# A change to a kernel

A Trainium2 kernel in raw Bass. Each change is traced through the code before it is run; then its result is given, and at the end why.

## The inputs

From the reference program:

~~~python
kernel_name = 'mk_xattn_ffn_d1_seqx_r8_74f95d'
~~~

The reference program's inputs, by name, type and shape:

~~~text
x: float32 [4, 256, 256]
itok_BxS_13_99985: int32 [4, 256]
ctx_2048: float32 [4, 256, 256]
L0_ffn_router_w: float32 [16, 256]
L0_ffn_e_bias: float32 [16]
L0_ffn_gate_up_proj: float32 [16, 192, 256]
L0_ffn_down_proj: float32 [16, 256, 96]
L0_ffn_shared_gate_w: float32 [96, 256]
L0_ffn_shared_up_w: float32 [96, 256]
L0_ffn_shared_down_w: float32 [256, 96]
~~~

## The kernel

This version passes the check below. Parts that the changes do not touch are left out, as marked.

~~~python
from contextlib import ExitStack
import concourse.bass as bass
from concourse import mybir
F32 = mybir.dt.float32
F32R = mybir.dt.float32r
I32 = mybir.dt.int32
U8 = mybir.dt.uint8
BF16 = mybir.dt.bfloat16
ALU = mybir.AluOpType
ACT = mybir.ActivationFunctionType
AX = mybir.AxisListType
P = 128
TOKENS = 1024
D = 256
KC = D // P
HALF = 512
HALVES = TOKENS // HALF
TT = HALF // P
E1 = 4
VOCAB = 12500
PER_EXPERT = VOCAB // E1
EPS = 1e-5
E2 = 16
TOP = 4
I = 96
CH = E2 * I // P
ITEMS = CH + 1
RW = I
SHK = P + I
SH = KC * SHK
CW = 2 * KC * P
GU = SH + CH * CW
WARM_UP = 14
LAG = 2
SENTINEL = -3.0e38
MARK = 3.0e38
STAGE = 1024
SLOTS = 4
SPREADS = SLOTS * STAGE // HALF
RING = HALVES * KC
def weight_pieces():
    pieces = [("ctx", e * KC * D, KC * D) for e in range(E1)]
    pieces += [("gu", 0, SH)] + [("gu", c, STAGE) for c in range(SH, GU, STAGE)]
    pieces += [("wd0", 0, D)] + [("wd", c, STAGE) for c in range(0, CH * D, STAGE)]
    return pieces
def build(nc, x_d, xt_d, ids_d, ctx_d, bias_d, gu_d, wd0_d, wd_d, consts_d, out_d):
    pieces = weight_pieces()
    last_piece = {what: n for n, (what, _, _) in enumerate(pieces)}
    with ExitStack() as ctx:
        def sb(name, shape, dt=F32):
            return ctx.enter_context(nc.sbuf_tensor(name, shape, dt))
        def sem(name):
            return ctx.enter_context(nc.semaphore(name))
        x = sb("x", [P, HALVES * TT, D])
        xt = sb("xt", [P, KC, TOKENS])
# ... lines 56 to 60 left out
        wd_hi = sb("wd_hi", [P, ITEMS, D], F32R)
        wd_lo = sb("wd_lo", [P, ITEMS, D], F32R)
# ... lines 63 to 66 left out
        stats = sb("stats", [P, TT, 6])
        meanvar = sb("meanvar", [P, TT, 2])
        vareps = sb("vareps", [P, TT])
        rstd = sb("rstd", [P, TT])
        power = sb("power", [P, TT])
        xn = sb("xn", [P, TT, D])
# ... lines 73 to 76 left out
        hid = sb("hid", [P, 2, HALF])
        h_hi = sb("h_hi", [P, RING + 1, HALF], F32R)
        h_lo = sb("h_lo", [P, RING + 1, HALF], F32R)
# ... lines 80 to 92 left out
        bank = [ctx.enter_context(nc.psum_tensor(f"bank{n}", [P, HALF], F32)) for n in range(8)]
        work = bank[0:4]
        side = bank[4:6]
        acc = bank[6:8]
# ... lines 97 to 100 left out
        out_written = sem("out_written")
        w_hi, w_lo = sem("w_hi"), sem("w_lo")
        consts, warm_set = sem("consts"), sem("warm_set")
        dstep = sem("dstep")
        varied, powered, normed = sem("varied"), sem("powered"), sem("normed")
        side_done = sem("side_done")
        xhi_done, xlo_done = sem("xhi_done"), sem("xlo_done")
        z_done, z_first, z_silu, h1_done = sem("z_done"), sem("z_first"), sem("z_silu"), sem("h1_done")
        z_picked = sem("z_picked")
        x1_done, x_copied = sem("x1_done"), sem("x_copied")
        rw_done, logits_done, scored, combined, combt_done = sem("rw_done"), sem("logits_done"), sem("scored"), sem("combined"), sem("combt_done")
        gate_done, up_done, silu_done, prod_done = sem("gate_done"), sem("up_done"), sem("silu_done"), sem("prod_done")
        hid_done, hhi_done, hlo_done, down_done = sem("hid_done"), sem("hhi_done"), sem("hlo_done"), sem("down_done")
        acc_done, out_ready = sem("acc_done"), sem("out_ready")
        side_order = [("n1", 0, 0, 4), ("n1", 0, 1, 5), ("n1", 1, 0, 4), ("n1", 1, 1, 5),
                      ("x1", 0, 0, 4), ("x1", 0, 1, 5), ("n2", 0, 0, 4), ("n2", 0, 1, 5),
                      ("router", 0, 0, 5), ("combt", 0, 0, 5),
                      ("x1", 1, 0, 4), ("x1", 1, 1, 5), ("n2", 1, 0, 4), ("n2", 1, 1, 5),
                      ("router", 1, 0, 5), ("combt", 1, 0, 5)]
        side_at = {u[:3]: n for n, u in enumerate(side_order)}
        def wait_side_read(eng, b, n):
            before = [u for u in side_order[:n] if u[3] == b]
            if not before:
                return
            what, h, k, _ = before[-1]
            if what in ("n1", "n2"):
                count = (HALVES * KC if what == "n2" else 0) + h * KC + k + 1
                eng.wait_ge(xhi_done, count)
                eng.wait_ge(xlo_done, count)
            elif what == "x1":
                eng.wait_ge(x_copied, h * KC + k + 1)
            elif what == "router":
                eng.wait_ge(scored, h + 1)
            else:
                eng.wait_ge(combt_done, h + 1)
        def side_bank(what, h, c):
            return bank[side_order[side_at[what, h, c]][3]]
        def widths(c):
            return I if c == 0 else P
        def gu_cols(c, k, up):
            if c == 0:
                at = k * SHK + up * P
                return slice(at, at + I)
            at = SH + (c - 1) * CW + (k * 2 + up) * P
            return slice(at, at + P)
        def parts_of_chunk(c):
            at = (c - 1) * P
            return [(max(e * I, at) - at, min((e + 1) * I, at + P) - at, e)
                    for e in range(at // I, (at + P - 1) // I + 1)]
        def gu_piece(c):
            return last_piece["ctx"] + 1 + (0 if c == 0 else 1 + (c - 1) * CW // STAGE)
        def wd_piece(c):
            return last_piece["wd0"] + (0 if c == 0 else 1 + (c - 1) * D // STAGE)
        mixes = [(1, 0, 0), (1, 0, 1), (1, 1, 0), (2, 0, 0), (2, 0, 1), (1, 1, 1), (2, 1, 0), (2, 1, 1)]
        mixed = {mix: n for n, mix in enumerate(mixes)}
        def wait_mixed(eng, n):
            layer, h, m = mixes[n]
            eng.wait_ge(h1_done if layer == 1 else x1_done, h * KC + m + 1)
        early = 8
        items = [(0, c) for c in range(early + 1)] + [(1, 0)]
        items += [(0, c) for c in range(early + 1, ITEMS)] + [(1, c) for c in range(1, ITEMS)]
        N = len(items)
        place = {item: g for g, item in enumerate(items)}
# ... lines 164 to 168 left out
        slot = {g: n % RING for n, g in enumerate(ring)} | {place[1, 0]: RING}
        former = {g: ring[n - RING] for n, g in enumerate(ring) if n >= RING}
        def routed(g):
            return sum(c > 0 for _, c in items[:g + 1])
        def wait_down(eng, g):
            h, c = items[g]
            if c == ITEMS - 1:
                eng.wait_ge(acc_done, (h + 1) * KC)
            else:
                eng.wait_ge(down_done, downs.index(g) + 1 - h)
        def gate_bank(g):
            return acc[0] if g == 0 else work[2 * ((g + 1) % 2)]
        def up_bank(g):
            return acc[1] if g == 0 else work[2 * ((g + 1) % 2) + 1]
# ... lines 183 to 199 left out
        def _(sp):
            def load_piece(n):
                if n >= SLOTS:
                    sp.wait_ge(w_hi, n - SLOTS + 1)
                    sp.wait_ge(w_lo, n - SLOTS + 1)
                dram, st, _, _ = piece_aps(n)
                sp.dma_start(st, dram).then_inc(slot_in[n % SLOTS], 16)
            sp.dma_start(x[:, 0:TT // 2], x_d[:, 0:TT // 2]).then_inc(x_in[0], 16)
            sp.dma_start(x[:, TT // 2:TT], x_d[:, TT // 2:TT]).then_inc(x_in[1], 16)
            load_piece(0)
            sp.dma_start(consts_sb[:], consts_d).then_inc(consts_in, 16)
            for n in range(1, SLOTS):
                load_piece(n)
            sp.dma_start(x[:, TT:], x_d[:, TT:]).then_inc(x_in[2], 16)
            sp.dma_start(ids[:], ids_d.partition_broadcast(P)).then_inc(ids_in, 16)
            for n in range(SLOTS, len(pieces)):
                load_piece(n)
                if n == 6:
                    sp.dma_start(xt[:], xt_d).then_inc(xt_in, 16)
                    sp.dma_start(bias[:], bias_d.partition_broadcast(P)).then_inc(bias_in, 16)
            def spread_combine_weights(h, c):
                n = h * CH + c - 1
                if c == 1:
                    sp.wait_ge(combt_done, h + 1)
                if n == 0:
                    sp.wait_ge(w_hi, len(pieces))
                    sp.wait_ge(w_lo, len(pieces))
                if n >= SPREADS:
                    sp.wait_ge(prod_done, n - SPREADS + 1)
                for first, last, e in parts_of_chunk(c):
                    sp.dma_start(spread[first:last, n % SPREADS],
                                 combt[e:e + 1, h].unsqueeze(1).to_broadcast([1, last - first, HALF])).then_inc(spread_in[n % SPREADS], 16)
            def write_output(h):
                for k in range(KC):
                    sp.wait_ge(out_ready, h * KC + k + 1)
                    sp.dma_start(out_d[:, k, h * HALF:(h + 1) * HALF],
                                 xt[:, k, h * HALF:(h + 1) * HALF]).then_inc(out_written, 16)
            for h in range(HALVES):
                for c in range(1, ITEMS):
                    spread_combine_weights(h, c)
                    if (h, c) == (1, SPREADS):
                        write_output(0)
            write_output(1)
            sp.wait_ge(out_written, 16 * HALVES * KC)
        @block.gpsimd
        def _(pool):
            nc.gpsimd.memset(warm[:], 0.0).then_inc(warm_set, 1)
            nc.gpsimd.memset(power[:], -0.5).then_inc(consts, 1)
            nc.gpsimd.memset(biased[:, :, E2:], SENTINEL).then_inc(consts, 1)
            pool.wait_ge(consts, 2)
            def low_part(n):
                pool.wait_ge(w_hi, n + 1)
                pool.wait_ge(slot_in[n % SLOTS], 16 * (n // SLOTS + 1))
                _, st, hi, lo = piece_aps(n)
                nc.gpsimd.tensor_tensor(lo, st, hi.bitcast(F32), ALU.subtract).then_inc(w_lo, 1)
            def rstd_of(n, cols=slice(0, TT)):
                pool.wait_ge(varied, n + 1)
                if n >= 2:
                    pool.wait_ge(normed, TT * (n - 1))
                nc.gpsimd.tensor_tensor(rstd[:, cols], vareps[:, cols], power[:, cols], ALU.pow).then_inc(powered, 1)
            rstd_of(0, slice(0, TT // 2))
            rstd_of(1, slice(TT // 2, TT))
            for n in range(E1):
                low_part(n)
            rstd_of(2)
            for n in range(E1, len(pieces)):
                if n == last_piece["wd"] - 1:
                    rstd_of(3)
                low_part(n)
            rstd_of(4)
        @block.scalar
        def _(act):
            def high_part(n):
                act.wait_ge(slot_in[n % SLOTS], 16 * (n // SLOTS + 1))
                _, st, hi, _ = piece_aps(n)
                nc.scalar.activation(hi, st, ACT.Copy).then_inc(w_hi, 1)
            def x_high(what, h, k):
                act.wait_ge(side_done, side_at[what, h, k] + 1)
                if what == "n2":
                    act.wait_ge(z_done, (mixed[1, h, KC - 1] + 1) * E1)
                nc.scalar.activation(xn_hi[:, h, k], side_bank(what, h, k)[:], ACT.Copy).then_inc(xhi_done, 1)
            def first_z(n):
                act.wait_ge(z_done, n * E1 + 1)
                if n >= 2:
                    wait_mixed(act, n - 2)
                nc.scalar.activation(prod[:, n % 2], work[0][:], ACT.Copy).then_inc(z_first, 1)
            def silu_z(n):
                act.wait_ge(z_picked, (n + 1) * (E1 - 1))
                if n >= 2:
                    wait_mixed(act, max(k for k in range(n) if mixes[k][0] == 1 and k % 2 == n % 2))
                nc.scalar.activation(act_sb[:, n % 2], prod[:, n % 2], ACT.Silu).then_inc(z_silu, 1)
            def copy_x1(h, k):
                act.wait_ge(side_done, side_at["x1", h, k] + 1)
                act.wait_ge(normed, TT * (h + 1))
                t = h * TT + k * (TT // KC)
                nc.scalar.activation(x[:, t:t + TT // KC].rearrange("p t d -> p (t d)"), side_bank("x1", h, k)[:],
                                     ACT.Copy).then_inc(x_copied, 1)
            def score(h):
                act.wait_ge(side_done, side_at["router", h, 0] + 1)
                if h:
                    act.wait_ge(combined, h)
                nc.scalar.activation(scores[:].rearrange("p t e -> p (t e)"),
                                     side_bank("router", h, 0)[:, 0:TT * E2], ACT.Sigmoid).then_inc(scored, 1)
            def combine_rows(h):
                act.wait_ge(side_done, side_at["combt", h, 0] + 1)
                nc.scalar.activation(combt[:, h], side_bank("combt", h, 0)[0:E2, :], ACT.Copy).then_inc(combt_done, 1)
            def router_logits(h):
                act.wait_ge(gate_done, place[h, 0] + 1)
                if h:
                    act.wait_ge(side_done, side_at["router", h - 1, 0] + 1)
                nc.scalar.activation(logits[RW:, :], gate_bank(place[h, 0])[RW:, :], ACT.Copy).then_inc(logits_done, 1)
            def silu_gate(g):
                w = widths(items[g][1])
                act.wait_ge(gate_done, g + 1)
                if g >= 2:
                    act.wait_ge(hid_done, g - 1)
                else:
                    act.wait_ge(h1_done, HALVES * KC)
                nc.scalar.activation(act_sb[0:w, g % 2], gate_bank(g)[0:w, :], ACT.Silu).then_inc(silu_done, 1)
            def hid_high(g):
                w = widths(items[g][1])
                act.wait_ge(hid_done, g + 1)
                if g in former:
                    wait_down(act, former[g])
                elif g < RING:
                    act.wait_ge(z_done, (mixed[2, g // KC, KC - 1] + 1) * E1)
                nc.scalar.activation(h_hi[0:w, slot[g]], hid[0:w, g % 2], ACT.Copy).then_inc(hhi_done, 1)
# ... lines 327 to 351 left out
            high_part(12)
            high_part(13)
            first_z(5)
            copy_x1(0, 0)
            copy_x1(0, 1)
            high_part(14)
            silu_z(5)
            for n in range(15, len(pieces)):
# ... lines 360 to 366 left out
            hid_high(0)
            first_z(7)
            for g in range(1, N):
                if g == 3:
                    copy_x1(1, 0)
                    copy_x1(1, 1)
                if g == place[1, 0] - 1:
                    x_high("n2", 1, 0)
                    x_high("n2", 1, 1)
                if g == place[1, 0] + 2:
                    score(1)
                if g == place[1, 1] - 1:
                    combine_rows(1)
                if g == place[1, 0]:
                    router_logits(1)
                silu_gate(g)
                if g == 1:
                    combine_rows(0)
                hid_high(g)
        @block.vector
        def _(dve):
            steps = [0]
            def step(ins):
                steps[0] += 1
                ins.then_inc(dstep, 1)
                return steps[0]
            def tile_stats(h, t):
                step(nc.vector.bn_stats(stats[:, t], x[:, h * TT + t]))
            def layer_norm_vars(tiles=range(TT)):
                dve.wait_ge(dstep, steps[0])
                for t in tiles:
                    step(nc.vector.bn_aggr(meanvar[:, t], stats[:, t]))
                dve.wait_ge(dstep, steps[0])
                s = slice(tiles[0], tiles[-1] + 1)
                nc.vector.tensor_scalar(vareps[:, s], meanvar[:, s, 1], EPS, None, ALU.add).then_inc(varied, 1)
            def layer_norm_apply(n, h, tiles=range(TT)):
                dve.wait_ge(powered, n + 1)
                if n > 1:
                    what, hh = [("n1", 0), ("n1", 1), ("n2", 0)][n - 2]
                    dve.wait_ge(side_done, side_at[what, hh, 1] + 1)
                for t in tiles:
                    nc.vector.tensor_scalar(xn[:, t], x[:, h * TT + t], meanvar[:, t, 0:1], rstd[:, t:t + 1],
                                            ALU.subtract, ALU.mult).then_inc(normed, 1)
            def x_low(what, h, k):
                n = (HALVES * KC if what == "n2" else 0) + h * KC + k
                dve.wait_ge(xhi_done, n + 1)
                dve.wait_ge(side_done, side_at[what, h, k] + 1)
                nc.vector.tensor_tensor(xn_lo[:, h, k], side_bank(what, h, k)[:], xn_hi[:, h, k].bitcast(F32),
                                        ALU.subtract).then_inc(xlo_done, 1)
            def thresholds(h):
                dve.wait_ge(ids_in, 16)
                for e in range(1, E1):
                    last = step(nc.vector.tensor_scalar(beyond[:, e - 1, h * HALF:(h + 1) * HALF],
                                                        ids[:, h * HALF:(h + 1) * HALF],
                                                        float(e * PER_EXPERT), None, ALU.is_ge))
                return last
            def pick(n, masked, experts=range(1, E1)):
                h = mixes[n][1]
                dve.wait_ge(z_first, n + 1)
                dve.wait_ge(dstep, masked)
                for e in experts:
                    dve.wait_ge(z_done, n * E1 + e + 1)
                    if e > 1:
                        dve.wait_ge(z_picked, n * (E1 - 1) + e - 1)
                    nc.vector.copy_predicated(prod[:, n % 2], beyond[:, e - 1, h * HALF:(h + 1) * HALF],
                                              work[e][:]).then_inc(z_picked, 1)
            def hidden_1(n):
                _, h, m = mixes[n]
                b = h * KC + m
                dve.wait_ge(z_silu, b + 1)
                last = step(nc.vector.tensor_tensor(hid[:, b % 2], act_sb[:, n % 2], prod[:, n % 2], ALU.mult))
                dve.wait_ge(dstep, last)
                last = step(nc.vector.tensor_scalar(h_hi[:, b], hid[:, b % 2], 1.0, None, ALU.mult))
                dve.wait_ge(dstep, last)
                nc.vector.tensor_tensor(h_lo[:, b], hid[:, b % 2], h_hi[:, b].bitcast(F32),
                                        ALU.subtract).then_inc(h1_done, 1)
            def add_block_1(n):
                _, h, m = mixes[n]
                dve.wait_ge(xt_in, 16)
                dve.wait_ge(z_picked, (n + 1) * (E1 - 1))
                o = xt[:, m, h * HALF:(h + 1) * HALF]
                nc.vector.tensor_tensor(o, prod[:, n % 2], o, ALU.add).then_inc(x1_done, 1)
            def router_low_rows():
                n = gu_piece(0)
                dve.wait_ge(w_hi, n + 1)
                dve.wait_ge(w_lo, n + 1)
                hi, lo = (w[:, 0:SH].rearrange("p (k c) -> p k c", k=KC) for w in (gu_hi, gu_lo))
                nc.vector.tensor_copy(hi[:, :, RW + E2:RW + 2 * E2], lo[:, :, RW:RW + E2].bitcast(F32)).then_inc(rw_done, 1)
            def mark_best(h):
                dve.wait_ge(scored, h + 1)
                dve.wait_ge(consts, 2)
                dve.wait_ge(bias_in, 16)
                last = step(nc.vector.tensor_tensor(
                    biased[:, :, 0:E2], scores[:], bias[:].unsqueeze(1).to_broadcast([P, TT, E2]), ALU.add))
                dve.wait_ge(dstep, last)
                for t in range(TT):
                    last = step(nc.vector.max(best[:, t], biased[:, t, 0:E2]))
                dve.wait_ge(dstep, last)
                last = step(nc.vector.memset(best[:, :, TOP:], SENTINEL))
                dve.wait_ge(dstep, last)
# ... lines 467 to 469 left out
            def normalise_scores(h, marks):
                if h:
                    dve.wait_ge(side_done, side_at["combt", h - 1, 0] + 1)
                dve.wait_ge(dstep, marks)
                last = step(nc.vector.scalar_tensor_tensor(out=weight[:], in0=marked[:, :, 0:E2], scalar=MARK, in1=scores[:],
                                                           op0=ALU.is_equal, op1=ALU.mult))
                dve.wait_ge(dstep, last)
                last = step(nc.vector.tensor_reduce(wsum[:], weight[:], AX.X, ALU.add))
                dve.wait_ge(dstep, last)
                last = step(nc.vector.tensor_scalar(wsume[:], wsum[:], 1e-20, None, ALU.add))
                dve.wait_ge(dstep, last)
                last = step(nc.vector.reciprocal(winv[:], wsume[:]))
                dve.wait_ge(dstep, last)
                nc.vector.tensor_tensor(comb[:], weight[:], winv[:].unsqueeze(2).to_broadcast([P, TT, E2]),
                                        ALU.mult).then_inc(combined, 1)
            def product(g):
                if items[g][1] == 0:
                    return
                dve.wait_ge(silu_done, g + 1)
                n = routed(g) - 1
                dve.wait_ge(spread_in[n % SPREADS], 16 * sum(
                    len(parts_of_chunk(m % CH + 1)) for m in range(n % SPREADS, n + 1, SPREADS)))
                if g < 2:
                    dve.wait_ge(x1_done, HALVES * KC)
                nc.vector.tensor_tensor(prod[:, g % 2], act_sb[:, g % 2], spread[:, n % SPREADS], ALU.mult).then_inc(prod_done, 1)
            def hidden_2(g):
                w = widths(items[g][1])
                if items[g][1] == 0:
                    dve.wait_ge(silu_done, g + 1)
                else:
                    dve.wait_ge(prod_done, routed(g))
                dve.wait_ge(up_done, g + 1)
                if g >= 2:
                    dve.wait_ge(hhi_done, g - 1)
                src = (act_sb if items[g][1] == 0 else prod)[0:w, g % 2]
                nc.vector.tensor_tensor(hid[0:w, g % 2], src, up_bank(g)[0:w, :], ALU.mult).then_inc(hid_done, 1)
            def hid_low(g):
                w = widths(items[g][1])
                dve.wait_ge(hhi_done, g + 1)
                nc.vector.tensor_tensor(h_lo[0:w, slot[g]], hid[0:w, g % 2], h_hi[0:w, slot[g]].bitcast(F32),
                                        ALU.subtract).then_inc(hlo_done, 1)
            def output(h):
                for k in range(KC):
                    dve.wait_ge(acc_done, h * KC + k + 1)
                    o = xt[:, k, h * HALF:(h + 1) * HALF]
                    nc.vector.tensor_tensor(o, acc[k][:], o, ALU.add).then_inc(out_ready, 1)
            for n, tiles in enumerate((range(TT // 2), range(TT // 2, TT))):
                dve.wait_ge(x_in[n], 16)
                for t in tiles:
                    tile_stats(0, t)
                layer_norm_vars(tiles)
            for n, tiles in enumerate((range(TT // 2), range(TT // 2, TT))):
                layer_norm_apply(n, 0, tiles)
            x_low("n1", 0, 0)
            x_low("n1", 0, 1)
            dve.wait_ge(x_in[2], 16)
            for t in range(TT):
                tile_stats(1, t)
            layer_norm_vars()
            masked = [thresholds(0)]
            layer_norm_apply(2, 1)
            pick(0, masked[0])
            x_low("n1", 1, 0)
            x_low("n1", 1, 1)
# ... lines 534 to 540 left out
            for n in (3, 4):
                pick(n, masked[0])
                add_block_1(n)
            dve.wait_ge(x_copied, 1)
            tile_stats(0, 0)
            tile_stats(0, 1)
            dve.wait_ge(x_copied, 2)
            tile_stats(0, 2)
            tile_stats(0, 3)
            layer_norm_vars()
            pick(5, masked[1])
            layer_norm_apply(3, 0)
            hidden_1(5)
            x_low("n2", 0, 0)
            x_low("n2", 0, 1)
# ... lines 556 to 564 left out
            for g in range(1, N):
# ... lines 566 to 573 left out
                    output(0)
                hid_low(g)
                if g == 4:
                    dve.wait_ge(x_copied, 2 * KC)
                    for t in range(TT):
                        tile_stats(1, t)
                    layer_norm_vars()
                if g == 5:
                    layer_norm_apply(4, 1)
                if g == place[1, 0] + 2:
                    normalise_scores(1, marks)
            output(1)
        @block.tensor
        def _(pe):
            def side_wait(what, h, c):
                u = side_at[what, h, c]
                b = side_order[u][3]
                wait_side_read(pe, b, u)
                return bank[b]
            def split_product(out, lhs, rhs, first, last):
                for n, (a, b) in enumerate(((0, 0), (0, 1), (1, 0))):
                    ins = nc.tensor.matmul(out, lhs[a], rhs[b], start=(first and n == 0), stop=(last and n == 2))
                return ins
            def norm_transposes(what, n, h, k):
                pe.wait_ge(normed, TT * (n + 1))
                b = side_wait(what, h, k)
                for t in range(TT):
                    ins = nc.tensor.transpose(b[:, t * P:(t + 1) * P], xn[:, t, k * P:(k + 1) * P], consts_sb[:, 0:P])
                ins.then_inc(side_done, 1)
            def x1_transposes(h, pair):
                pe.wait_ge(x1_done, (h + 1) * KC)
                b = side_wait("x1", h, pair)
                for t in range(TT // KC):
                    at = h * HALF + (pair * (TT // KC) + t) * P
                    for k in range(KC):
                        ins = nc.tensor.transpose(b[:, t * D + k * P:t * D + (k + 1) * P], xt[:, k, at:at + P],
                                                  consts_sb[:, 0:P])
                ins.then_inc(side_done, 1)
            def mix(n, between=lambda: None, after=0):
                layer, h, m = mixes[n]
                f = slice(m * P, (m + 1) * P)
                if layer == 1:
                    parts = [(xn_hi[:, h, k], xn_lo[:, h, k]) for k in range(KC)]
                else:
                    parts = [(h_hi[:, h * KC + k], h_lo[:, h * KC + k]) for k in range(KC)]
                def operands(k, low):
                    if layer == 1:
                        pe.wait_ge(xlo_done if low else xhi_done, h * KC + k + 1)
                    else:
                        pe.wait_ge(h1_done, h * KC + k + 1)
                def bank_read(e):
                    if n > 0 and e == 0:
                        pe.wait_ge(z_first, n)
                    elif n > 0:
                        pe.wait_ge(z_picked, (n - 1) * (E1 - 1) + e)
                def term(e, k, a, b, start=False, stop=False):
                    return nc.tensor.matmul(work[e][:], (ctx_hi, ctx_lo)[a][:, e, k, f], parts[k][b], start=start, stop=stop)
                if layer == 2 and m == 0:
                    for k in range(KC):
                        operands(k, False)
                        for e in range(E1):
                            if k == 0:
                                bank_read(e)
                            term(e, k, 0, 0, start=(k == 0))
                            term(e, k, 0, 1)
                            ins = term(e, k, 1, 0, stop=(k == KC - 1))
                            if k == KC - 1:
                                ins.then_inc(z_done, 1)
                        if k == 0:
                            between()
                    return
                for e in range(E1):
                    if n == 0:
                        pe.wait_ge(w_hi, e + 1)
                        pe.wait_ge(w_lo, e + 1)
                    bank_read(e)
                    for i, (a, b) in enumerate(((0, 0), (1, 0), (0, 1))):
                        for k in range(KC):
                            if e == 0 and a == 0:
                                operands(k, b == 1)
                            ins = term(e, k, a, b, start=(i == 0 and k == 0), stop=(i == 2 and k == KC - 1))
                    ins.then_inc(z_done, 1)
                    if e == after:
                        between()
            def router(h):
                pe.wait_ge(logits_done, h + 1)
                b = side_wait("router", h, 0)
                for t in range(TT):
                    ins = nc.tensor.matmul(b[:, t * E2:(t + 1) * E2], logits[RW:, t * P:(t + 1) * P],
                                           consts_sb[RW:, P:], start=True, stop=True)
                ins.then_inc(side_done, 1)
            def combine_transposes(h):
                pe.wait_ge(combined, h + 1)
                b = side_wait("combt", h, 0)
                for t in range(TT):
                    ins = nc.tensor.transpose(b[0:E2, t * P:(t + 1) * P], comb[:, t], consts_sb[:, 0:P])
                ins.then_inc(side_done, 1)
            def gate_or_up(g, up):
                h, c = items[g]
                w = widths(c)
                if h == 0:
                    n = gu_piece(c)
                    pe.wait_ge(w_hi, n + 1)
                    pe.wait_ge(w_lo, n + 1)
                if c == 0:
                    pe.wait_ge(rw_done, 1)
                    pe.wait_ge(xhi_done, (HALVES + h + 1) * KC)
                    pe.wait_ge(xlo_done, (HALVES + h + 1) * KC)
                if g == 1 and not up:
                    pe.wait_ge(z_first, len(mixes))
                    pe.wait_ge(z_picked, len(mixes) * (E1 - 1) - 2)
                elif g == 2 and not up:
                    pe.wait_ge(z_picked, len(mixes) * (E1 - 1))
                elif g > 2 and up:
                    pe.wait_ge(hid_done, g - 1)
                elif g > 2:
                    pe.wait_ge(silu_done, g - 1)
                    if items[g - 2][1] == 0:
                        pe.wait_ge(logits_done, items[g - 2][0] + 1)
                out = (up_bank if up else gate_bank)(g)
                for k in range(KC):
                    cols = gu_cols(c, k, up)
                    wide = slice(cols.start, cols.start + P) if c == 0 and not up else cols
                    rows = wide.stop - wide.start
                    nc.tensor.matmul(out[0:rows, :], gu_hi[:, wide], xn_hi[:, h, k], start=(k == 0), stop=False)
                    nc.tensor.matmul(out[0:w, :], gu_lo[:, cols], xn_hi[:, h, k], start=False, stop=False)
                    ins = nc.tensor.matmul(out[0:rows, :], gu_hi[:, wide], xn_lo[:, h, k], start=False, stop=(k == KC - 1))
                ins.then_inc(up_done if up else gate_done, 1)
            def down(g):
                h, c = items[g]
                w = widths(c)
                if h == 0:
                    n = wd_piece(c)
                    pe.wait_ge(w_hi, n + 1)
                    pe.wait_ge(w_lo, n + 1)
                if g == 0:
                    pe.wait_ge(logits_done, 1)
                elif c == 0:
                    pe.wait_ge(out_ready, h * KC)
                pe.wait_ge(hlo_done, g + 1)
                for k in range(KC):
                    cols = slice(k * P, (k + 1) * P)
                    ins = split_product(acc[k][:], (wd_hi[0:w, c, cols], wd_lo[0:w, c, cols]),
                                        (h_hi[0:w, slot[g]], h_lo[0:w, slot[g]]), c == 0, c == ITEMS - 1)
                    if c == ITEMS - 1:
                        ins.then_inc(acc_done, 1)
                    elif k == KC - 1:
                        ins.then_inc(down_done, 1)
            pe.wait_ge(warm_set, 1)
            for _ in range(WARM_UP):
                nc.tensor.matmul(bank[7][:], warm[:, 0:P], warm[:], start=True, stop=True)
            pe.wait_ge(consts_in, 16)
            norm_transposes("n1", 0, 0, 0)
            norm_transposes("n1", 0, 0, 1)
            mix(0)
            mix(1, lambda: (norm_transposes("n1", 1, 1, 0), norm_transposes("n1", 1, 1, 1)))
            for n in range(2, 5):
                mix(n)
            mix(5, lambda: (x1_transposes(0, 0), x1_transposes(0, 1)), 1)
            mix(6, lambda: (norm_transposes("n2", 2, 0, 0), norm_transposes("n2", 2, 0, 1)))
            gate_or_up(0, False)
            gate_or_up(0, True)
            router(0)
            mix(7)
            for g in range(1, N):
# ... lines 739 to 747 left out
                    norm_transposes("n2", 3, 1, 1)
                if g == place[1, 0] + 1:
                    router(1)
                if g == place[1, 1] - 2:
                    combine_transposes(1)
                if g >= LAG and downs_at[g - LAG]:
                    for n in downs_at[g - LAG]:
                        down(n)
            for n in range(N - LAG, N):
                down(n)
def kernel(**inputs):
    import numpy as np
    import concourse.bacc as bacc
    from concourse.bass_utils import run_bass_kernel_spmd
    a = {k: np.asarray(v) for k, v in inputs.items()}
    gup, dp = a["L0_ffn_gate_up_proj"], a["L0_ffn_down_proj"]
    gate = gup[:, :I, :].reshape(E2 * I, D)
    up = gup[:, I:, :].reshape(E2 * I, D)
    def feature_major(*mats):
        return np.stack([m.T.reshape(KC, P, m.shape[0]).transpose(1, 0, 2) for m in mats], axis=2)
    router = a["L0_ffn_router_w"]
    shared = feature_major(np.concatenate([a["L0_ffn_shared_gate_w"], router, router, a["L0_ffn_shared_up_w"]]))
    routed = feature_major(gate, up).reshape(P, KC, 2, CH, P).transpose(0, 3, 1, 2, 4).reshape(P, CH * CW)
    ids = a["itok_BxS_13_99985"].reshape(TOKENS)
    arrays = {
        "x_d": a["x"].reshape(HALVES * TT, P, D).transpose(1, 0, 2),
        "xt_d": a["x"].reshape(TOKENS, KC, P).transpose(2, 1, 0),
        "ids_d": ids,
        "ctx_d": a["ctx_2048"].transpose(2, 0, 1).reshape(KC, P, E1, D).transpose(1, 2, 0, 3),
        "bias_d": a["L0_ffn_e_bias"],
        "gu_d": np.concatenate([shared.reshape(P, SH), routed], axis=1),
        "wd0_d": a["L0_ffn_shared_down_w"].T,
        "wd_d": dp.transpose(0, 2, 1).reshape(CH, P, D).transpose(1, 0, 2).reshape(P, CH * D),
        "consts_d": np.concatenate([np.eye(P), np.tile(np.eye(E2), (P // E2, 1))], axis=1).astype(np.float32),
    }
    arrays = {k: np.ascontiguousarray(v) for k, v in arrays.items()}
    nc = bacc.Bacc("TRN2", target_bir_lowering=False, num_devices=1)
    aps = [nc.dram_tensor(k, v.shape, mybir.dt.from_np(v.dtype), kind="ExternalInput").ap() for k, v in arrays.items()]
    out = nc.dram_tensor("out_d", (P, KC, TOKENS), F32, kind="ExternalOutput").ap()
    build(nc, *aps, out)
    r = run_bass_kernel_spmd(nc, [arrays], core_ids=[0])
    got = r.results[0]["out_d"]
    return np.ascontiguousarray(got.transpose(1, 0, 2).reshape(D, TOKENS).T).reshape(a["x"].shape)
~~~

## The check

Each version is built for the chip and then run in the instruction-level simulator with its race detector on. The run must end, and the outputs must be finite and agree with the reference within bounds. A version can fail by a data race, a semaphore race, a deadlock, NaN or inf, wrong values, a read of memory that it has not written, or a refusal by the build. The simulator fills memory that was never written with NaN and refuses most reads of bytes that still belong to an earlier tile.

## Change 1, to the kernel above

~~~diff
--- before.py
+++ after.py
@@ -106,14 +106,15 @@
         side_done = sem("side_done")
         xhi_done, xlo_done = sem("xhi_done"), sem("xlo_done")
         z_done, z_first, z_silu, h1_done = sem("z_done"), sem("z_first"), sem("z_silu"), sem("h1_done")
+        h1_high = sem("h1_high")
         z_picked = sem("z_picked")
-        x1_done, x_copied = sem("x1_done"), sem("x_copied")
+        x1_done = sem("x1_done")
         rw_done, logits_done, scored, combined, combt_done = sem("rw_done"), sem("logits_done"), sem("scored"), sem("combined"), sem("combt_done")
         gate_done, up_done, silu_done, prod_done = sem("gate_done"), sem("up_done"), sem("silu_done"), sem("prod_done")
         hid_done, hhi_done, hlo_done, down_done = sem("hid_done"), sem("hhi_done"), sem("hlo_done"), sem("down_done")
         acc_done, out_ready = sem("acc_done"), sem("out_ready")
         side_order = [("n1", 0, 0, 4), ("n1", 0, 1, 5), ("n1", 1, 0, 4), ("n1", 1, 1, 5),
-                      ("x1", 0, 0, 4), ("x1", 0, 1, 5), ("n2", 0, 0, 4), ("n2", 0, 1, 5),
+                      ("x1", 0, 0, 6), ("x1", 0, 1, 7), ("n2", 0, 0, 4), ("n2", 0, 1, 5),
                       ("router", 0, 0, 5), ("combt", 0, 0, 5),
                       ("x1", 1, 0, 4), ("x1", 1, 1, 5), ("n2", 1, 0, 4), ("n2", 1, 1, 5),
                       ("router", 1, 0, 5), ("combt", 1, 0, 5)]
@@ -128,7 +129,7 @@
                 eng.wait_ge(xhi_done, count)
                 eng.wait_ge(xlo_done, count)
             elif what == "x1":
-                eng.wait_ge(x_copied, h * KC + k + 1)
+                eng.wait_ge(normed, TT * (HALVES + h + 1))
             elif what == "router":
                 eng.wait_ge(scored, h + 1)
             else:
@@ -143,6 +144,10 @@
                 return slice(at, at + I)
             at = SH + (c - 1) * CW + (k * 2 + up) * P
             return slice(at, at + P)
+        def outs(h):
+            last = h == HALVES - 1
+            parts = [2 if last and k == KC - 1 else 1 for k in range(KC)]
+            return [(k, slice(n * HALF // parts[k], (n + 1) * HALF // parts[k])) for k in range(KC) for n in range(parts[k])]
         def parts_of_chunk(c):
             at = (c - 1) * P
             return [(max(e * I, at) - at, min((e + 1) * I, at + P) - at, e)
@@ -230,17 +235,17 @@
                     sp.dma_start(spread[first:last, n % SPREADS],
                                  combt[e:e + 1, h].unsqueeze(1).to_broadcast([1, last - first, HALF])).then_inc(spread_in[n % SPREADS], 16)
             def write_output(h):
-                for k in range(KC):
-                    sp.wait_ge(out_ready, h * KC + k + 1)
-                    sp.dma_start(out_d[:, k, h * HALF:(h + 1) * HALF],
-                                 xt[:, k, h * HALF:(h + 1) * HALF]).then_inc(out_written, 16)
+                for n, (k, t) in enumerate(outs(h)):
+                    sp.wait_ge(out_ready, h * KC + n + 1)
+                    s = slice(h * HALF + t.start, h * HALF + t.stop)
+                    sp.dma_start(out_d[:, k, s], xt[:, k, s]).then_inc(out_written, 16)
             for h in range(HALVES):
                 for c in range(1, ITEMS):
                     spread_combine_weights(h, c)
                     if (h, c) == (1, SPREADS):
                         write_output(0)
             write_output(1)
-            sp.wait_ge(out_written, 16 * HALVES * KC)
+            sp.wait_ge(out_written, 16 * sum(len(outs(h)) for h in range(HALVES)))
         @block.gpsimd
         def _(pool):
             nc.gpsimd.memset(warm[:], 0.0).then_inc(warm_set, 1)
@@ -288,12 +293,6 @@
                 if n >= 2:
                     wait_mixed(act, max(k for k in range(n) if mixes[k][0] == 1 and k % 2 == n % 2))
                 nc.scalar.activation(act_sb[:, n % 2], prod[:, n % 2], ACT.Silu).then_inc(z_silu, 1)
-            def copy_x1(h, k):
-                act.wait_ge(side_done, side_at["x1", h, k] + 1)
-                act.wait_ge(normed, TT * (h + 1))
-                t = h * TT + k * (TT // KC)
-                nc.scalar.activation(x[:, t:t + TT // KC].rearrange("p t d -> p (t d)"), side_bank("x1", h, k)[:],
-                                     ACT.Copy).then_inc(x_copied, 1)
             def score(h):
                 act.wait_ge(side_done, side_at["router", h, 0] + 1)
                 if h:
@@ -352,8 +351,6 @@
             high_part(12)
             high_part(13)
             first_z(5)
-            copy_x1(0, 0)
-            copy_x1(0, 1)
             high_part(14)
             silu_z(5)
             for n in range(15, len(pieces)):
@@ -367,21 +364,18 @@
             hid_high(0)
             first_z(7)
             for g in range(1, N):
-                if g == 3:
-                    copy_x1(1, 0)
-                    copy_x1(1, 1)
                 if g == place[1, 0] - 1:
                     x_high("n2", 1, 0)
                     x_high("n2", 1, 1)
                 if g == place[1, 0] + 2:
                     score(1)
-                if g == place[1, 1] - 1:
-                    combine_rows(1)
                 if g == place[1, 0]:
                     router_logits(1)
                 silu_gate(g)
                 if g == 1:
                     combine_rows(0)
+                if g == place[1, 1] - 1:
+                    combine_rows(1)
                 hid_high(g)
         @block.vector
         def _(dve):
@@ -390,8 +384,15 @@
                 steps[0] += 1
                 ins.then_inc(dstep, 1)
                 return steps[0]
-            def tile_stats(h, t):
-                step(nc.vector.bn_stats(stats[:, t], x[:, h * TT + t]))
+            def tile_to_norm(n, t):
+                if n < HALVES:
+                    return x[:, n * TT + t]
+                at = t % (TT // KC) * D
+                return side_bank("x1", n - HALVES, t // (TT // KC))[:, at:at + D]
+            def tile_stats(n, t):
+                if n >= HALVES:
+                    dve.wait_ge(side_done, side_at["x1", n - HALVES, t // (TT // KC)] + 1)
+                step(nc.vector.bn_stats(stats[:, t], tile_to_norm(n, t)))
             def layer_norm_vars(tiles=range(TT)):
                 dve.wait_ge(dstep, steps[0])
                 for t in tiles:
@@ -399,13 +400,13 @@
                 dve.wait_ge(dstep, steps[0])
                 s = slice(tiles[0], tiles[-1] + 1)
                 nc.vector.tensor_scalar(vareps[:, s], meanvar[:, s, 1], EPS, None, ALU.add).then_inc(varied, 1)
-            def layer_norm_apply(n, h, tiles=range(TT)):
-                dve.wait_ge(powered, n + 1)
-                if n > 1:
-                    what, hh = [("n1", 0), ("n1", 1), ("n2", 0)][n - 2]
+            def layer_norm_apply(n, tiles=range(TT)):
+                dve.wait_ge(powered, n + 2 if n > 0 or tiles[0] > 0 else 1)
+                if n > 0:
+                    what, hh = [("n1", 0), ("n1", 1), ("n2", 0)][n - 1]
                     dve.wait_ge(side_done, side_at[what, hh, 1] + 1)
                 for t in tiles:
-                    nc.vector.tensor_scalar(xn[:, t], x[:, h * TT + t], meanvar[:, t, 0:1], rstd[:, t:t + 1],
+                    nc.vector.tensor_scalar(xn[:, t], tile_to_norm(n, t), meanvar[:, t, 0:1], rstd[:, t:t + 1],
                                             ALU.subtract, ALU.mult).then_inc(normed, 1)
             def x_low(what, h, k):
                 n = (HALVES * KC if what == "n2" else 0) + h * KC + k
@@ -436,8 +437,8 @@
                 dve.wait_ge(z_silu, b + 1)
                 last = step(nc.vector.tensor_tensor(hid[:, b % 2], act_sb[:, n % 2], prod[:, n % 2], ALU.mult))
                 dve.wait_ge(dstep, last)
-                last = step(nc.vector.tensor_scalar(h_hi[:, b], hid[:, b % 2], 1.0, None, ALU.mult))
-                dve.wait_ge(dstep, last)
+                nc.vector.tensor_scalar(h_hi[:, b], hid[:, b % 2], 1.0, None, ALU.mult).then_inc(h1_high, 1)
+                dve.wait_ge(h1_high, b + 1)
                 nc.vector.tensor_tensor(h_lo[:, b], hid[:, b % 2], h_hi[:, b].bitcast(F32),
                                         ALU.subtract).then_inc(h1_done, 1)
             def add_block_1(n):
@@ -509,17 +510,17 @@
                 nc.vector.tensor_tensor(h_lo[0:w, slot[g]], hid[0:w, g % 2], h_hi[0:w, slot[g]].bitcast(F32),
                                         ALU.subtract).then_inc(hlo_done, 1)
             def output(h):
-                for k in range(KC):
+                for n, (k, t) in enumerate(outs(h)):
                     dve.wait_ge(acc_done, h * KC + k + 1)
-                    o = xt[:, k, h * HALF:(h + 1) * HALF]
-                    nc.vector.tensor_tensor(o, acc[k][:], o, ALU.add).then_inc(out_ready, 1)
+                    o = xt[:, k, h * HALF + t.start:h * HALF + t.stop]
+                    nc.vector.tensor_tensor(o, acc[k][:, t], o, ALU.add).then_inc(out_ready, 1)
             for n, tiles in enumerate((range(TT // 2), range(TT // 2, TT))):
                 dve.wait_ge(x_in[n], 16)
                 for t in tiles:
                     tile_stats(0, t)
                 layer_norm_vars(tiles)
             for n, tiles in enumerate((range(TT // 2), range(TT // 2, TT))):
-                layer_norm_apply(n, 0, tiles)
+                layer_norm_apply(0, tiles)
             x_low("n1", 0, 0)
             x_low("n1", 0, 1)
             dve.wait_ge(x_in[2], 16)
@@ -527,7 +528,7 @@
                 tile_stats(1, t)
             layer_norm_vars()
             masked = [thresholds(0)]
-            layer_norm_apply(2, 1)
+            layer_norm_apply(1)
             pick(0, masked[0])
             x_low("n1", 1, 0)
             x_low("n1", 1, 1)
@@ -541,15 +542,13 @@
             for n in (3, 4):
                 pick(n, masked[0])
                 add_block_1(n)
-            dve.wait_ge(x_copied, 1)
-            tile_stats(0, 0)
-            tile_stats(0, 1)
-            dve.wait_ge(x_copied, 2)
-            tile_stats(0, 2)
-            tile_stats(0, 3)
+            for t in range(TT):
+                tile_stats(2, t)
             layer_norm_vars()
-            pick(5, masked[1])
-            layer_norm_apply(3, 0)
+            pick(5, masked[1], [1, 2])
+            layer_norm_apply(2, [0])
+            pick(5, masked[1], [3])
+            layer_norm_apply(2, [1, 2, 3])
             hidden_1(5)
             x_low("n2", 0, 0)
             x_low("n2", 0, 1)
@@ -574,12 +573,11 @@
                     output(0)
                 hid_low(g)
                 if g == 4:
-                    dve.wait_ge(x_copied, 2 * KC)
                     for t in range(TT):
-                        tile_stats(1, t)
+                        tile_stats(3, t)
                     layer_norm_vars()
                 if g == 5:
-                    layer_norm_apply(4, 1)
+                    layer_norm_apply(3)
                 if g == place[1, 0] + 2:
                     normalise_scores(1, marks)
             output(1)
@@ -590,14 +588,11 @@
                 b = side_order[u][3]
                 wait_side_read(pe, b, u)
                 return bank[b]
-            def split_product(out, lhs, rhs, first, last):
-                for n, (a, b) in enumerate(((0, 0), (0, 1), (1, 0))):
-                    ins = nc.tensor.matmul(out, lhs[a], rhs[b], start=(first and n == 0), stop=(last and n == 2))
-                return ins
             def norm_transposes(what, n, h, k):
-                pe.wait_ge(normed, TT * (n + 1))
                 b = side_wait(what, h, k)
                 for t in range(TT):
+                    if k == 0:
+                        pe.wait_ge(normed, TT * n + t + 1)
                     ins = nc.tensor.transpose(b[:, t * P:(t + 1) * P], xn[:, t, k * P:(k + 1) * P], consts_sb[:, 0:P])
                 ins.then_inc(side_done, 1)
             def x1_transposes(h, pair):
@@ -609,7 +604,7 @@
                         ins = nc.tensor.transpose(b[:, t * D + k * P:t * D + (k + 1) * P], xt[:, k, at:at + P],
                                                   consts_sb[:, 0:P])
                 ins.then_inc(side_done, 1)
-            def mix(n, between=lambda: None, after=0):
+            def mix(n, between=lambda: None, after=0, late=False):
                 layer, h, m = mixes[n]
                 f = slice(m * P, (m + 1) * P)
                 if layer == 1:
@@ -620,7 +615,7 @@
                     if layer == 1:
                         pe.wait_ge(xlo_done if low else xhi_done, h * KC + k + 1)
                     else:
-                        pe.wait_ge(h1_done, h * KC + k + 1)
+                        pe.wait_ge(h1_done if low else h1_high, h * KC + k + 1)
                 def bank_read(e):
                     if n > 0 and e == 0:
                         pe.wait_ge(z_first, n)
@@ -629,18 +624,26 @@
                 def term(e, k, a, b, start=False, stop=False):
                     return nc.tensor.matmul(work[e][:], (ctx_hi, ctx_lo)[a][:, e, k, f], parts[k][b], start=start, stop=stop)
                 if layer == 2 and m == 0:
-                    for k in range(KC):
-                        operands(k, False)
-                        for e in range(E1):
-                            if k == 0:
-                                bank_read(e)
-                            term(e, k, 0, 0, start=(k == 0))
-                            term(e, k, 0, 1)
-                            ins = term(e, k, 1, 0, stop=(k == KC - 1))
-                            if k == KC - 1:
-                                ins.then_inc(z_done, 1)
-                        if k == 0:
-                            between()
+                    for e in range(E1):
+                        if e == 0:
+                            operands(0, False)
+                        bank_read(e)
+                        term(e, 0, 0, 0, start=True)
+                        term(e, 0, 1, 0)
+                        if e == 0:
+                            operands(0, True)
+                        term(e, 0, 0, 1)
+                    between()
+                    operands(1, False)
+                    groups = [range(E1)] if late else [[e] for e in range(E1)]
+                    for group in groups:
+                        for e in group:
+                            term(e, 1, 0, 0)
+                            term(e, 1, 1, 0)
+                        if group[0] == 0:
+                            operands(1, True)
+                        for e in group:
+                            term(e, 1, 0, 1, stop=True).then_inc(z_done, 1)
                     return
                 for e in range(E1):
                     if n == 0:
@@ -699,7 +702,7 @@
                     nc.tensor.matmul(out[0:w, :], gu_lo[:, cols], xn_hi[:, h, k], start=False, stop=False)
                     ins = nc.tensor.matmul(out[0:rows, :], gu_hi[:, wide], xn_lo[:, h, k], start=False, stop=(k == KC - 1))
                 ins.then_inc(up_done if up else gate_done, 1)
-            def down(g):
+            def down(g, outputs=range(KC)):
                 h, c = items[g]
                 w = widths(c)
                 if h == 0:
@@ -710,15 +713,18 @@
                     pe.wait_ge(logits_done, 1)
                 elif c == 0:
                     pe.wait_ge(out_ready, h * KC)
-                pe.wait_ge(hlo_done, g + 1)
-                for k in range(KC):
+                hi, lo = h_hi[0:w, slot[g]], h_lo[0:w, slot[g]]
+                for k in outputs:
                     cols = slice(k * P, (k + 1) * P)
-                    ins = split_product(acc[k][:], (wd_hi[0:w, c, cols], wd_lo[0:w, c, cols]),
-                                        (h_hi[0:w, slot[g]], h_lo[0:w, slot[g]]), c == 0, c == ITEMS - 1)
+                    pe.wait_ge(hhi_done, g + 1)
+                    nc.tensor.matmul(acc[k][:], wd_hi[0:w, c, cols], hi, start=(c == 0), stop=False)
+                    nc.tensor.matmul(acc[k][:], wd_lo[0:w, c, cols], hi, start=False, stop=False)
+                    pe.wait_ge(hlo_done, g + 1)
+                    ins = nc.tensor.matmul(acc[k][:], wd_hi[0:w, c, cols], lo, start=False, stop=(c == ITEMS - 1))
                     if c == ITEMS - 1:
                         ins.then_inc(acc_done, 1)
-                    elif k == KC - 1:
-                        ins.then_inc(down_done, 1)
+                if c < ITEMS - 1 and KC - 1 in outputs:
+                    ins.then_inc(down_done, 1)
             pe.wait_ge(warm_set, 1)
             for _ in range(WARM_UP):
                 nc.tensor.matmul(bank[7][:], warm[:, 0:P], warm[:], start=True, stop=True)
@@ -730,7 +736,7 @@
             for n in range(2, 5):
                 mix(n)
             mix(5, lambda: (x1_transposes(0, 0), x1_transposes(0, 1)), 1)
-            mix(6, lambda: (norm_transposes("n2", 2, 0, 0), norm_transposes("n2", 2, 0, 1)))
+            mix(6, lambda: (norm_transposes("n2", 2, 0, 0), norm_transposes("n2", 2, 0, 1)), late=True)
             gate_or_up(0, False)
             gate_or_up(0, True)
             router(0)
@@ -748,13 +754,14 @@
                     norm_transposes("n2", 3, 1, 1)
                 if g == place[1, 0] + 1:
                     router(1)
-                if g == place[1, 1] - 2:
+                if g == place[1, 1] - 1:
                     combine_transposes(1)
                 if g >= LAG and downs_at[g - LAG]:
                     for n in downs_at[g - LAG]:
                         down(n)
-            for n in range(N - LAG, N):
-                down(n)
+            for k in range(KC):
+                for n in range(N - LAG, N):
+                    down(n, [k])
 def kernel(**inputs):
     import numpy as np
     import concourse.bacc as bacc
~~~

### Trace

1. The diff in order.
   - Semaphores: `h1_high` is added and `x_copied` removed.
   - `side_order`: x1 of half 0 moves to banks 6 and 7. Release of an x1 bank now rests on `normed`.
   - `outs(h)`: half 1, k=1 is stored in two pieces. This touches `write_output`, `output` and the `out_written` total.
   - ACT: `copy_x1` goes, and `combine_rows(1)` moves behind `silu_gate(13)`.
   - DVE: stats and normalisation of x1 read PSUM directly. `layer_norm_apply` loses `h` and gets new `powered` counts. `pick(5)` is split. `hidden_1` increments `h1_high`.
   - PE: `norm_transposes` waits per tile. `mix` of layer 2 is reordered, with a `late` form. `down` waits for hi, then lo, and takes `outputs`. `combine_transposes(1)` moves one item later, and the last two downs run per k.

2. Constants: TT=4, KC=2, CH=12, ITEMS=13, RING=4. Pieces are 4+1+6+1+3=15. Items give N=26, with `place[1,0]`=9, (0,9..12) at 10..13, and `place[1,1]`=14.

3. Banks 6 and 7 before x1 of half 0. `wait_side_read` finds no earlier user and returns without a wait. The only earlier writer is the warm-up on bank 7. It is on PE, where the Trainium skill (TensorE page) states that matmuls start and complete in program order. No other engine reads that warm-up result.

4. Banks 6 and 7 after x1. Could `gate_or_up(0)` overwrite them while DVE still normalises? It writes `acc[0]` and `acc[1]`, and with c==0 both calls wait `xhi_done >= 6` and `xlo_done >= 6`. `xhi_done` 6 needs `side_done` of n2 half 0, whose transposes waited `normed` 9..12. The twelfth `normed` is the last tile of `layer_norm_apply(2, [1,2,3])`, so all DVE reads have completed.

5. Writer to reader. `tile_stats(2,t)` waits `side_done` 5 for t=0,1 and 6 for t=2,3, matching indices 4 and 5. PE may write bank 7 while DVE reads bank 6, which are different banks. The slice starts at `t % 2 * 256`, and `x1_transposes` writes tile t at `t*D + k*P`, so the columns agree. For half 1, indices 10 and 11 give 11 and 12. Bank 4 is released by `xhi_done`/`xlo_done` 5, bank 5 by `combt_done` 1. The n2 half 1 transposes wait `normed >= 4*(2+1+1) = 16`, which is the final count.

6. Legality: `bn_stats` and `tensor_scalar` each take one PSUM tensor. The mean and rstd pointers lie in SBUF, and DVE may read PSUM.

7. `normed` and `powered` counts. Apply calls increment 2, 2, 4, 1, 3, 4, which makes 16. `powered` waits are 1, 2, 3, 4, 4, 5, against five `rstd_of` calls. `rstd_of(3)` waits `normed` 8 and `rstd_of(4)` waits 12, so rstd is not overwritten early. xn reuse: n=1, 2, 3 wait for n1/0, n1/1 and n2/0 at k=1, the right predecessors.

8. `norm_transposes` drops the wait for k=1. Printed calls run k=0 first, ending on `normed >= 4n+4`, and k=1 follows on the same PE queue. Bank 5's previous reader is covered by `side_wait`. The half 1 k=0 call is in lines left out.

9. Does the split `pick(5)` block anything? After [1,2], `layer_norm_apply(2,[0])` waits `powered` 4. `rstd_of(3)` sits in front of low piece 13 and needs w_hi only through piece 12, plus `varied` 4, which DVE has already issued. ACT issues high pieces 12 and 13 before `first_z(5)`. Then [3] waits `z_done` 24 and `z_picked` 17, and reaches 18. PE mix 5 waits on pick 4 at most, and its x1 transposes need `x1_done` 2 from mixes 3 and 4. There is no cycle.

10. `h1_high`. `hidden_1` runs with b=0,1,2,3 and increments once each. DVE waits b+1 before forming h_lo, so the same-engine read is covered. `mix(3)` waits 1 then 2, and `mix(6)` waits 3 then 4. `dstep` skips one count, but `steps` skips it too.

11. Order inside `mix(6)`. First pass: e=0 waits `z_first` 6, and e=3 waits `z_picked` 18. Each bank gets start=True, then (1,0), then `h1_done` 3 and (0,1). `between()` needs `normed` 12, which DVE issues before `hidden_1(5)`. Then `h1_high` 4, the hi terms for four banks, `h1_done` 4, the low terms and `z_done` 25..28 in order. Each e has its own bank and one start, so no accumulation is cleared. All six products per bank are present. In `mix(3)` the groups are single, and only the first waits for the low part, which suffices.

12. `down`. Could `hhi_done` instead of `hlo_done` let down(0) hit banks 6/7 under a reader? `hhi_done` 1 follows `hid_done` 1, which read the up bank and followed `silu_done` 1. The router rows are covered by `logits_done` 1. For (1,0), `out_ready` 2 covers both accumulators. The low matmul still waits `hlo_done`.

13. Last downs. k=0: items 24 and 25 into bank 6, `acc_done` 3. k=1: item 24 increments `down_done`, item 25 `acc_done` 4. `output(1)` reads bank 6 while PE writes bank 7. Ordinary downs increment `down_done` once, behind all uses of the slot. Slots of 24 and 25 have no successor.

14. `outs`. Half 0 gives 2 entries and half 1 gives (0,0:512), (1,0:256), (1,256:512). `out_ready` reaches 5, SP waits 3, 4, 5, and `out_written` ends at 80. The offset h*KC is 2, equal to half 0's count. Both k=1 pieces wait `acc_done` 4.

15. Moved combine. PE item 13 needs `combined` 2 (DVE item 11) and `scored` 2 (ACT item 11). ACT `silu_gate(13)` needs `gate_done` 14 and `hid_done` 12, then `combine_rows(1)` needs `side_done` 16. Beside `w_hi` and `w_lo`, the printed waits of gate/up 13 ask for at most `silu_done` 12 and `hid_done` 12, so none needs `hid_high(13)`. SP spread n=12 needs `combt_done` 2, first consumed by product(14). The exact place of PE's gates is in lines left out, but either order of gates and transposes leaves ACT reachable.

16. Waits lost with `copy_x1`. `output(0)` overwrites xt, which PE's x1 transposes read. DVE itself now waits `side_done` 6, and 12 for half 1, so that order holds. ACT's act_sb, h_hi and xn_hi writes keep their own `h1_done` and `z_done` waits. x is no longer rewritten.

17. Weighing: no fault is met. The riskiest access is DVE's read of x1 in banks 6 and 7, which `gate_or_up(0)` reuses; `pe.wait_ge(xhi_done, (HALVES + h + 1) * KC)` closes it through `normed` 12. What remains is the small risk in the lines left out. The forecast is a pass.

Verdict before the run: it passes the check (chance of passing: 90 in 100).

### Result

The version passed the check.

## Why change 1 passed

A near version failed with a data race:

~~~text
PsumBankConflict: PSUM bank conflict (core 0): DVE READ(bank7) and the earlier PE WRITE(bank7) both use PSUM bank 7, partitions 0-31, and nothing orders them: the earlier instruction is PE instruction #741 and engine DVE is only synchronized with PE instructions through #738.
Prior Instruction I-2127 :  PE Matmult wait:S[hlo_done]>=26 out=[dt.float32@bank7_set+256:[[512, 128], [1, 256]]] in=[dt.float32r@h_lo_set+256:[[2560, 128], [1, 256]], dt.float32r@wd_hi_set+3200:[[3328, 128], [1, 128]]] start_tensor_calc=False stop_tensor_calc=True tile_size=(128, 128) tile_position=(0, 0)  update:S[acc_done]++1
[cut]
~~~

From that version to this one:

~~~diff
--- before.py
+++ after.py
@@ -145,11 +145,8 @@
             at = SH + (c - 1) * CW + (k * 2 + up) * P
             return slice(at, at + P)
-        def out_parts(k):
-            parts = 2 if k == KC - 1 else 1
-            return [slice(n * HALF // parts, (n + 1) * HALF // parts) for n in range(parts)]
         def outs(h):
-            if h < HALVES - 1:
-                return [(k, slice(0, HALF)) for k in range(KC)]
-            return [(k, t) for k in range(KC) for t in out_parts(k)]
+            last = h == HALVES - 1
+            parts = [2 if last and k == KC - 1 else 1 for k in range(KC)]
+            return [(k, slice(n * HALF // parts[k], (n + 1) * HALF // parts[k])) for k in range(KC) for n in range(parts[k])]
         def parts_of_chunk(c):
             at = (c - 1) * P
@@ -515,5 +512,5 @@
             def output(h):
                 for n, (k, t) in enumerate(outs(h)):
-                    dve.wait_ge(acc_done, h * KC + n + 1)
+                    dve.wait_ge(acc_done, h * KC + k + 1)
                     o = xt[:, k, h * HALF + t.start:h * HALF + t.stop]
                     nc.vector.tensor_tensor(o, acc[k][:, t], o, ALU.add).then_inc(out_ready, 1)
@@ -720,13 +717,11 @@
                 for k in outputs:
                     cols = slice(k * P, (k + 1) * P)
-                    for t in (out_parts(k) if g == N - 1 else [slice(0, HALF)]):
-                        pe.wait_ge(hhi_done, g + 1)
-                        nc.tensor.matmul(acc[k][:, t], wd_hi[0:w, c, cols], hi[:, t], start=(c == 0), stop=False)
-                        nc.tensor.matmul(acc[k][:, t], wd_lo[0:w, c, cols], hi[:, t], start=False, stop=False)
-                        pe.wait_ge(hlo_done, g + 1)
-                        ins = nc.tensor.matmul(acc[k][:, t], wd_hi[0:w, c, cols], lo[:, t], start=False,
-                                               stop=(c == ITEMS - 1 and t.stop == HALF))
-                        if c == ITEMS - 1:
-                            ins.then_inc(acc_done, 1)
+                    pe.wait_ge(hhi_done, g + 1)
+                    nc.tensor.matmul(acc[k][:], wd_hi[0:w, c, cols], hi, start=(c == 0), stop=False)
+                    nc.tensor.matmul(acc[k][:], wd_lo[0:w, c, cols], hi, start=False, stop=False)
+                    pe.wait_ge(hlo_done, g + 1)
+                    ins = nc.tensor.matmul(acc[k][:], wd_hi[0:w, c, cols], lo, start=False, stop=(c == ITEMS - 1))
+                    if c == ITEMS - 1:
+                        ins.then_inc(acc_done, 1)
                 if c < ITEMS - 1 and KC - 1 in outputs:
                     ins.then_inc(down_done, 1)
~~~

The place that could most easily break is the end of the kernel, where half 1's k=1 result is stored in two pieces while its accumulation stays whole. Here `down` makes one low matmul per k over all 512 columns and increments `acc_done` on it. Bank 7 is therefore finished at `acc_done` 4. `dve.wait_ge(acc_done, h * KC + k + 1)` makes both pieces, columns 0:256 and 256:512, wait for 4.

The near version also split the last item's matmuls by column and incremented `acc_done` per piece, with `dve.wait_ge(acc_done, h * KC + n + 1)`. Its first piece could start at 4 while PE still wrote the second piece at 5. The message shows that second write: `bank7_set+256`, 256 columns, waiting `hlo_done` 26, with `update:S[acc_done]++1`. The columns are disjoint, but the bank and the partitions are the same. The rule, in the message and in the Trainium skill's PSUM page, is that two engines are kept apart by bank and quadrant, not by address. That the DVE read is the first piece's `tensor_tensor` in `output(1)` is likely; its line is cut.

DVE's direct reads of x1 in banks 6 and 7 are ordered before `gate_or_up(0)` by `pe.wait_ge(xhi_done, (HALVES + h + 1) * KC)`, through `normed` 12.

On a chip. No chip run of this version is shown, and a pass in the simulator leaves that open.

The trace in hindsight. The forecast was right. Steps 13 and 14 decided it: `acc_done` 4 comes from the last bank 7 matmul, and "Both k=1 pieces wait `acc_done` 4". Step 17 ranked the x1 reads in banks 6 and 7 as riskiest; steps 4 and 5 close them, though the near version broke at the output. Step 15's "none needs `hid_high(13)`" speaks of gate/up 13, whose printed waits beside `w_hi` and `w_lo`, `silu_done` 12 and `hid_done` 12, recount correctly. Steps 8 and 15 rested partly on left-out PE lines, and the pass settles both for the simulator.

To carry over. When a store of a PSUM result is split into column pieces, check that each piece's wait covers the last matmul into the whole bank, since disjoint columns of one bank and quadrant still conflict between engines.
